# A change to a kernel

A Trainium2 kernel in raw Bass. Each change is traced through the code before it is run; then its result is given, and at the end why.

## The inputs

From the reference program:

~~~python
kernel_name = 'mk_gps_d1_gnn_r8_932bf4'
~~~

The reference program's inputs, by name, type and shape:

~~~text
x: float32 [6250, 256]
src: int32 [106250]
dst: int32 [106250]
edge_weight: float32 [106250]
L0_gnn_W1: float32 [256, 256]
L0_gnn_b1: float32 [256]
L0_gnn_W2: float32 [256, 256]
L0_gnn_b2: float32 [256]
L0_mix_Wqkv: float32 [256, 768]
L0_mix_Wout: float32 [256, 256]
L0_mix_gamma: float32 [256]
L0_ffn_Wr: float32 [256, 8]
L0_ffn_br: float32 [8]
L0_ffn_ln_g: float32 [8, 256]
L0_ffn_ln_b: float32 [8, 256]
L0_ffn_W1: float32 [8, 256, 1024]
L0_ffn_b1: float32 [8, 1024]
L0_ffn_W2: float32 [8, 1024, 256]
L0_ffn_b2: float32 [8, 256]
~~~

## The kernel

This version passes the check below. Parts that the changes do not touch are left out, as marked.

~~~python
import concourse.bass as bass
from concourse import mybir
from contextlib import ExitStack
F32 = mybir.dt.float32
F16 = mybir.dt.float16
I32 = mybir.dt.int32
U32 = mybir.dt.uint32
ALU = mybir.AluOpType
ACT = mybir.ActivationFunctionType
X = mybir.AxisListType.X
P = 128
N = 6250
D = 256
# ... lines 14 to 20 stand in the diff
PER_IT = 2 * HALF
EIT = -(-E // (P * PER_IT))
ET = EIT * PER_IT
EB = -(-ET // P)
GROUP = 4
W = 64
# ... lines 27 to 50 stand in the diff
                            gnn_W1, gnn_b1, gnn_W2, gnn_b2, Wqkv, Wout, gamma, Wr, br, out)
        with ExitStack() as part:
            experts(nc, part, banks, base, pid, ident, padrow, slots, ln_g, ln_b, ffn_W1, ffn_b1, ffn_W2, ffn_b2, out)
class Chain:
    def __init__(self, eng, sem, start=0):
        self.eng, self.sem, self.start, self.n = eng, sem, start, 0
    def did(self, ins):
        ins.then_inc(self.sem, 1)
        self.n += 1
    def settle(self):
        self.eng.wait_ge(self.sem, self.start + self.n)
# ... lines 62 to 64 left out
def nodes_and_edges(nc, part, banks, base, pid, ident, padrow, xn_table, slots, x, src, dst, edge_weight,
                    gnn_W1, gnn_b1, gnn_W2, gnn_b2, Wqkv, Wout, gamma, Wr, br, out):
    def sb(name, shape, dt=F32):
        return part.enter_context(nc.sbuf_tensor(name, shape, dt))
    def sem(name):
        return part.enter_context(nc.semaphore(name))
# ... lines 71 to 90 left out
    ends = sb("edge_ends", [P, 3, EB])
# ... lines 92 to 108 left out
    iota = sb("iota", [P, P])
# ... lines 110 to 113 left out
    zeros = sb("zeros", [P, D + KC])
# ... lines 115 to 123 left out
    brow = sb("brow", [1, 2, D])
# ... lines 125 to 131 stand in the diff
    xn_in = sb("xn_in", [P, D])
# ... lines 133 to 144 left out
    mv = sb("mv", [P, 3, 2])
# ... lines 146 to 148 left out
    rs = sb("rs", [P, 4])
# ... lines 150 to 152 left out
    x2n = sb("x2n", [P, D])
    x2T = sb("x2T", [P, KC, P])
    row = sb("row", [P, ROW])
    lg = sb("lg", [P, NEXP])
    top = sb("top", [P, NEXP])
    topi = sb("topi", [P, NEXP], U32)
    topf = sb("topf", [P, 2])
# ... lines 160 to 167 left out
    psT = banks[2]
# ... lines 169 to 175 left out
    s_const = sem("s_const")
# ... lines 177 to 203 left out
    s_got = [[sem(f"s_got{h}_{k}") for k in range(HALF)] for h in range(2)]
    s_mult = sem("s_mult")
    s_acc = sem("s_acc")
# ... lines 207 to 213 stand in the diff
    s_ckd = sem("s_ckd")
# ... lines 215 to 224 left out
    s_g = sem("s_g")
# ... lines 226 to 236 left out
    s_out = sem("s_out")
# ... lines 238 to 246 left out
    s_sc = [sem(f"s_sc{k}") for k in range(2)]
# ... lines 248 to 256 left out
    def _(sp):
# ... lines 258 to 264 left out
        sp.wait_ge(s_const, 3)
        sp.dma_start(xall[0:LAST, FULL, :], x[FULL * P:N, :]).then_inc(s_x[6], 16)
        with sp.Fori(0, 6) as g:
            for h in range(2):
                sp.wait_ge(s_xs, 2 * g + h + 1)
                sp.dma_start(xn_table[bass.ds((2 * g + h) * 4 * P, 4 * P), :].rearrange("(t p) d -> p t d", p=P),
                             xs[:, h, :, :]).then_inc(s_tab[h], 16)
                sp.wait_ge(s_tab[h], 16 * g + 16)
                sp.sem_inc(s_stored, 1)
# ... lines 274 to 280 stand in the diff
            sp.wait_ge(s_cT, t + 1)
            sp.dma_start(xin[0:rows, b, :], xn_table[bass.ds(t * P, rows), :]).then_inc(s_cl[b], 16)
        def xn_load(t):
            rows = rows_of(t)
            sp.wait_ge(s_nT, t + 1)
            sp.dma_start(xn_in[0:rows, :], xn_table[bass.ds(t * P, rows), :]).then_inc(s_nl, 16)
        def x_load(t):
            rows = rows_of(t)
            sp.wait_ge(s_x2free, t + 1)
            sp.dma_start(x_in[0:rows, :], x[bass.ds(t * P, rows), :]).then_inc(s_nlx, 16)
        def node_store(t):
            rows = rows_of(t)
# ... lines 293 to 300 stand in the diff
        with sp.Fori(0, FULL - 1) as t:
# ... lines 302 to 308 left out
        sp.wait_ge(s_out, 16 * NT + 16)
    @block.gpsimd
    def _(pool):
        def diagonal(buf, op, fill, pattern, mult, base_=0):
            return pool.affine_select(out=buf, in_=buf, compare_op=op, fill=fill, base=base_, pattern=pattern,
                                      channel_multiplier=mult)
        pool.memset(ident[:, :], 0.0).then_inc(s_gp, 1)
# ... lines 316 to 320 left out
        pool.iota(iota8[:, :], pattern=[[1, NEXP]], base=0, channel_multiplier=0,
                  allow_small_or_imprecise_dtypes=True).then_inc(s_gp, 1)
        pool.iota(base[:, :], pattern=[[CAP, NEXP]], base=0, channel_multiplier=0,
# ... lines 324 to 330 stand in the diff
                  allow_small_or_imprecise_dtypes=True).then_inc(s_gp, 1)
        pool.wait_ge(s_gp, 10)
        diagonal(ident[:, :], ALU.not_equal, 1.0, [[-1, P]], 1).then_inc(s_gp, 1)
        diagonal(tri[:, :], ALU.is_gt, 0.0, [[1, P]], -1).then_inc(s_gp, 1)
        view = first4[:, :].rearrange("p (g r) -> p g r", r=GROUP)
# ... lines 336 to 343 stand in the diff
        with pool.If(bad):
            with pool.Fori(0, ET) as t:
                pool.wait_ge(s_gi, t + 1)
                pool.sem_inc(s_hold, 1)
                pool.indirect_dma_start(out=got[0][:, 0, :], out_offset=None, in_=xn_table[:, :],
                                        in_offset=bass.IndirectOffsetOnAxis(ap=gidx[:, 0:1], axis=0)).then_inc(s_gg, 16)
        def gathers(i, h):
            pool.wait_ge(s_idx, 2 * i + h + 1)
            pool.sem_inc(s_hold, 1)
            for k in range(HALF):
                pool.indirect_dma_start(out=got[h][:, k, :], out_offset=None, in_=xn_table[:, :],
                                        in_offset=bass.IndirectOffsetOnAxis(ap=idx[h][:, k:k + 1], axis=0)
                                        ).then_inc(s_got[h][k], 16)
        def scatters(t):
            rows = rows_of(t)
            pool.wait_ge(s_slot, t + 2)
            pool.sem_inc(s_hold, 1)
            for k in range(2):
                pool.indirect_dma_start(out=slots[:, :], out_offset=bass.IndirectOffsetOnAxis(ap=slot[0:rows, k:k + 1], axis=0),
                                        in_=row[0:rows, :], in_offset=None).then_inc(s_sc[k], 16)
# ... lines 364 to 376 left out
    def _(act):
# ... lines 378 to 409 left out
        for c in range(KC):
            last = act.activation(xsT[:, 0, c, 0:P], banks[c][:, 0:P], ACT.Copy)
        last.then_inc(s_xsT, 1)
        for m, wt in enumerate((w1T, w2T)):
            act.wait_ge(s_wt, m + 1)
# ... lines 415 to 421 stand in the diff
        def context_exp(t, h):
# ... lines 423 to 436 left out
        def node(n, m):
# ... lines 438 to 455 left out
            for k in range(3):
                act.wait_ge(s_v, 3 * n + k + 1)
                act.activation(sd[r, k + 1:k + 2], mv[r, k, 1:2], ACT.Sqrt, bias=eps[r, 0:1]).then_inc(s_sd, 1)
                if k == 1:
                    act.wait_ge(s_x2T, n + 1)
                    act.activation(x2T[:, :, 0:rows], banks[7][:, 0:256].rearrange("p (c n) -> p c n", c=KC)[:, :, 0:rows],
                                   ACT.Copy).then_inc(s_x2Tc, 1)
# ... lines 463 to 472 left out
    def _(dve):
# ... lines 474 to 476 left out
        dve.memset(xall[:, FULL, :], 0.0).then_inc(s_const, 1)
# ... lines 478 to 485 stand in the diff
        LB = ET - (EB - 1) * P
# ... lines 487 to 501 left out
        dve.reduce_max(badc[:, :], ends[:, :, :].rearrange("p k b -> p (k b)"), axis=X).then_inc(s_bad, 1)
# ... lines 503 to 589 left out
        GPH = HALF // GROUP
# ... lines 591 to 595 left out
        def hots(i, h, ks=range(HALF)):
# ... lines 597 to 603 left out
        def adds(i, h):
            dve.wait_ge(s_mult, 2 * i + h + 1)
            stage(i + 1, h)
            if h == 0:
                dve.load(d0, dst0[0:1, bass.ds(i * 2 * GPH, 2 * GPH)])
            for g in range(GPH):
                dve.wait_ge(s_acc, 2 * GPH + (2 * i + h) * GPH + g)
                first = dve.snap(d0[h * GPH + g], min_val=0, max_val=N - 1)
                view = acc[:, :, bass.ds(first, W)]
                dve.tensor_tensor(view, view, psE[h][:, g * KC * W:(g + 1) * KC * W].rearrange("p (c w) -> p c w", c=KC),
                                  ALU.add).then_inc(s_acc, 1)
# ... lines 615 to 617 left out
        def keys_values(t, h):
# ... lines 619 to 621 left out
            dve.tensor_tensor(ek[r, h, :], psKV[h][r, 0:D], kmaxb[r, :], ALU.subtract)
            dve.tensor_scalar(v[r, h, :], psKV[h][r, D:2 * D], 0.0, None, op0=ALU.add).then_inc(s_ckd, 1)
# ... lines 624 to 632 stand in the diff
        with dve.Fori(0, CTX_IT - 1) as i:
# ... lines 634 to 639 left out
        def node_front(n, i):
# ... lines 641 to 644 left out
            dve.wait_ge(s_acc, 2 * GPH + 2 * GPH * (EIT if i is None else i))
            dve.scalar_tensor_tensor(out=sT[:, :, 0:rows], in0=nT[:, :, 0:rows], scalar=1.0,
                                     in1=acc[:, :, bass.ds(n * P, rows)], op0=ALU.add, op1=ALU.mult).then_inc(s_sT, 1)
# ... lines 648 to 650 left out
            ch.did(dve.reduce_max(hd[r, 0, :], q8, axis=X))
            fill(i, 1, (4,))
# ... lines 653 to 658 stand in the diff
            dve.tensor_tensor(qn8, eq8, hd[r, 2, :].unsqueeze(2).to_broadcast([rows, HEADS, DH]), ALU.mult).then_inc(s_qn, 1)
            dve.wait_ge(s_gr, n + 2)
            dve.scalar_tensor_tensor(out=gl[r, :], in0=gr[r, :], scalar=0.2, in1=gr[r, :], op0=ALU.mult, op1=ALU.max).then_inc(s_lk, 1)
            assert ch.n == FRONT, ch.n
        def node_back(n, i):
# ... lines 664 to 668 left out
            dve.bn_aggr(mv[r, 0, :], bn[r, 0, :]).then_inc(s_v, 1)
# ... lines 670 to 706 left out
            dve.bn_aggr(mv[r, 2, :], bn[r, 2, :]).then_inc(s_v, 1)
            assert ch.n == BACK, ch.n
        def router_top(m, i):
# ... lines 710 to 719 left out
            ch.settle()
            dve.tensor_tensor(gt[r, 0:1], top[r, 1:2], top[r, 0:1], ALU.subtract).then_inc(s_d, 1)
# ... lines 722 to 732 stand in the diff
            ch.settle()
            dve.tensor_tensor(oh[r, 2, :], oh[r, 0, :], oh[r, 1, :], ALU.add).then_inc(s_both, 1)
            fill(i, 1, (3,))
            return ch
# ... lines 737 to 742 stand in the diff
            ch.did(dve.tensor_tensor(rk[r, :], banks[7][r, 264:264 + NEXP], base[r, :], ALU.add))
            ch.settle()
            ch.did(dve.reciprocal(gt[r, 3:4], gt[r, 2:3]))
# ... lines 746 to 759 left out
        def node(i, n, m):
# ... lines 761 to 764 left out
            node_front(n, i)
# ... lines 766 to 775 stand in the diff
        dve.wait_ge(s_cc, NT + 2)
        one(dve.reciprocal(ksum[:, :], psC[:, D:D + KC]))
        one(dve.tensor_scalar(ksum[:, :], ksum[:, :], float(DH) ** -0.5, None, op0=ALU.mult))
# ... lines 779 to 796 left out
    def _(pe):
# ... lines 798 to 804 stand in the diff
        pe.sem_inc(s_stored, 2)
# ... lines 806 to 810 left out
        pe.wait_ge(s_const, 10)
# ... lines 812 to 823 left out
        mm(banks[6][:, 0:P], badc[:, 0:1].to_broadcast([P, P]), ident[:, :], True, True).then_inc(s_badb, 1)
# ... lines 825 to 868 left out
        def edges(i, q):
            h, g = divmod(q, HALF // GROUP)
            if g == 0:
                pe.wait_ge(s_acc, (2 * i + h + 1) * (HALF // GROUP))
                pe.wait_ge(s_hot, 2 * i + h + 1)
            for k in range(g * GROUP, (g + 1) * GROUP):
                pe.wait_ge(s_got[h][k], 16 * i + 16)
                for c in range(KC):
                    last = mm(psE[h][:, (g * KC + c) * W:(g * KC + c + 1) * W], got[h][:, k, c * P:(c + 1) * P],
                              hot[h][:, k, :], g == 0 and k == 0 and c == 0, k == HALF - 1 and c == KC - 1,
                              skip_group_check=True)
            if k == HALF - 1:
                last.then_inc(s_mult, 1)
        def ctx_T(t, b, loads):
            h, rows = b % 2, rows_of(t)
            pe.wait_ge(s_cl[b], 16 * loads)
            pe.wait_ge(s_cx, t + 1)
            for k in range(KC):
                last = pe.transpose(psTc[h][:, k * P:k * P + rows], xin[0:rows, b, k * P:(k + 1) * P], ident[0:rows, 0:rows])
            last.then_inc(s_cT, 1)
# ... lines 889 to 902 left out
            last.then_inc(s_cc, 1)
# ... lines 904 to 912 stand in the diff
        mm(psC[:, 0:D + KC], zeros[:, 0:P], zeros[:, 0:D + KC], True, False, skip_group_check=True)
        ctx_T(0, 0, 1)
        ctx_T(1, 1, 1)
# ... lines 916 to 952 left out
        def node_mix(n):
            rows = rows_of(n)
            pe.wait_ge(s_qTc, n + 1)
            for c in range(KC):
                last = mm(banks[6][0:rows, 0:D], qT[:, c, 0:rows], M[:, c, :], c == 0, c == KC - 1)
            last.then_inc(s_mix, 1)
# ... lines 959 to 970 left out
        def ranks(m):
            rows = rows_of(m)
            pe.wait_ge(s_both, m + 1)
            mm(banks[7][0:rows, 264:264 + NEXP], tri[0:rows, 0:rows], oh[0:rows, 2, :], True, True)
# ... lines 975 to 991 stand in the diff
            node(i, i - (CTX_IT + 1), i - (CTX_IT + 2))
# ... lines 993 to 996 left out
def experts(nc, part, banks, base, pid, ident, padrow, slots, ln_g, ln_b, ffn_W1, ffn_b1, ffn_W2, ffn_b2, out):
    def sb(name, shape, dt=F32):
        return part.enter_context(nc.sbuf_tensor(name, shape, dt))
# ... lines 1000 to 1044 stand in the diff
    s_w1s = sem("f_w1s")
    s_hi = sem("f_hi")
    s_hi2 = sem("f_hi2")
    s_lo = sem("f_lo")
    s_pb = sem("f_pb")
    s_pi = sem("f_pi")
    s_pad = sem("f_pad")
    s_tab = sem("f_tab")
    s_padded = sem("f_padded")
    s_xe = [sem(f"f_xe{h}") for h in range(2)]
    s_hold = sem("f_hold")
    s_T = sem("f_T")
    s_xh = sem("f_xh")
    s_xl = sem("f_xl")
    s_H = sem("f_H")
    s_gelu = sem("f_gelu")
    s_hh = sem("f_hh")
    s_hl = sem("f_hl")
    s_Y = sem("f_Y")
    s_y1 = sem("f_y1")
    s_gt = sem("f_gt")
# ... lines 1066 to 1072 stand in the diff
        sp.dma_start(grow[:, 0, :], ln_g).then_inc(s_b, 16)
        sp.dma_start(grow[:, 1, :], ln_b).then_inc(s_b, 16)
        sp.dma_start(b1raw[:, :], ffn_b1).then_inc(s_b, 16)
        sp.dma_start(b2[:, :], ffn_b2.rearrange("e d -> (e d)").partition_broadcast(P)).then_inc(s_b, 16)
# ... lines 1077 to 1140 stand in the diff
            tile(2 * i + 1, 1)
    @block.vector
    def _(dve):
# ... lines 1144 to 1169 stand in the diff
        ch(dve.tensor_copy(b1[:, :].rearrange("p (e c) -> p e c", c=HC),
                           banks[0][:, 32:96].rearrange("p (c e) -> p e c", c=HC)))
# ... lines 1172 to 1246 stand in the diff
                pe.transpose(banks[0][:, (2 * k + c) * NEXP:(2 * k + c + 1) * NEXP], grow[:, k, c * P:(c + 1) * P], ident[0:NEXP, 0:NEXP])
        for c in range(HC):
            last = pe.transpose(banks[0][:, 32 + c * NEXP:32 + (c + 1) * NEXP], b1raw[:, c * P:(c + 1) * P], ident[0:NEXP, 0:NEXP])
# ... lines 1250 to 1259 stand in the diff
        def transposes(j, h, i):
# ... lines 1261 to 1306 stand in the diff
_PAD = {'src': 0, 'dst': N - 1, 'edge_weight': 0}
def kernel(**inputs):
# ... lines 1309 to 1313 left out
    arrays, args = {}, []
    for name in _INS:
        a = _np.ascontiguousarray(inputs[name])
        if name in _PAD:
# ... lines 1318 to 1324 stand in the diff
~~~

## The check

Each version is built for the chip and then run in the instruction-level simulator with its race detector on. The run must end, and the outputs must be finite and agree with the reference within bounds. A version can fail by a data race, a semaphore race, a deadlock, NaN or inf, wrong values, a read of memory that it has not written, or a refusal by the build. The simulator fills memory that was never written with NaN and refuses most reads of bytes that still belong to an earlier tile.

## Change 1, to the kernel above

~~~diff
--- before.py
+++ after.py
@@ -14,7 +14,7 @@
 KC = D // P
 NT = -(-N // P)
 FULL = N // P
-LAG = 8
+LAG = 6
 LAST = N - FULL * P
 E = 106250
 HALF = 8
@@ -27,24 +27,25 @@
 ACCN = NT * P + W
 HEADS = 8
 DH = D // HEADS
-CTX = 4
+CTX = 8
 CTX_IT = FULL // CTX
+XB = 4
 NEXP = 8
 H = 1024
 HC = H // P
-CAP = NT * P + P
+CAP = NT * P + 2 * P
 ROW = D + 4
-SLOT_TILES = 2 * (-(-(2 * N // P + NEXP) // 2))
+PAIRS = 2 * (-(-(2 * N // (2 * P) + NEXP) // 2))
 WSCALE = 64.0
 def program(nc, x, src, dst, edge_weight, gnn_W1, gnn_b1, gnn_W2, gnn_b2, Wqkv, Wout, gamma,
             Wr, br, ln_g, ln_b, ffn_W1, ffn_b1, ffn_W2, ffn_b2, out):
     xn_table = nc.dram_tensor("xn_table", (N, D), F32, kind="Internal").ap()
-    slots = nc.dram_tensor("slots", (NEXP * CAP + P, ROW), F32, kind="Internal").ap()
+    slots = nc.dram_tensor("slots", (NEXP * CAP + 2 * P, ROW), F32, kind="Internal").ap()
     with ExitStack() as ctx:
         base = ctx.enter_context(nc.sbuf_tensor("base", [P, NEXP], F32))
         pid = ctx.enter_context(nc.sbuf_tensor("pid", [P, 1], F32))
         ident = ctx.enter_context(nc.sbuf_tensor("ident", [P, P], F32))
-        padrow = ctx.enter_context(nc.sbuf_tensor("padrow", [P, ROW], F32))
+        padrow = ctx.enter_context(nc.sbuf_tensor("padrow", [P, 2, ROW], F32))
         banks = [ctx.enter_context(nc.psum_tensor(f"bank{i}", [P, 512], F32)) for i in range(8)]
         with ExitStack() as part:
             nodes_and_edges(nc, part, banks, base, pid, ident, padrow, xn_table, slots, x, src, dst, edge_weight,
@@ -125,7 +126,7 @@
     bsum = sb("bsum", [1, D])
     br_row = sb("br_row", [1, NEXP])
     gam = sb("gam", [P, D])
-    xin = sb("xin", [P, CTX, D])
+    xin = sb("xin", [P, XB, D])
     xT = sb("xT", [P, 2, KC, P])
     ek = sb("ek", [P, 2, D])
     v = sb("v", [P, 2, D])
@@ -207,7 +208,7 @@
     s_hold = sem("s_hold")
     s_holdv, s_holdp = sem("s_holdv"), sem("s_holdp")
     s_gi, s_gg, s_gm, s_gd, s_gc = (sem(f"s_general{i}") for i in range(5))
-    s_cl = [sem(f"s_cl{b}") for b in range(CTX)]
+    s_cl = [sem(f"s_cl{b}") for b in range(XB)]
     s_cT = sem("s_cT")
     s_cx = sem("s_cx")
     s_ckv = sem("s_ckv")
@@ -274,7 +275,7 @@
         sp.wait_ge(s_xs, 13)
         sp.dma_start(xn_table[FULL * P:N, :], xs[0:LAST, 0, 0, :]).then_inc(s_tab[0], 16)
         sp.wait_ge(s_tab[0], 16 * 7)
-        sp.dma_start(out[N:N + P, :], zeros[:, 0:D]).then_inc(s_out, 16)
+        sp.dma_start(out[N:N + 2 * P, :].rearrange("(a p) d -> p a d", p=P), zeros[:, 0:D].unsqueeze(1).to_broadcast([P, 2, D])).then_inc(s_out, 16)
         sp.sem_inc(s_table, 1)
         def context_load(t, b):
             rows = rows_of(t)
@@ -293,8 +294,8 @@
             sp.wait_ge(s_x2, t + 1)
             sp.dma_start(out[bass.ds(t * P, rows), :], x2[0:rows, :]).then_inc(s_out, 16)
         with sp.Fori(0, CTX_IT) as i:
-            for b in range(CTX):
-                context_load(i * CTX + b, b)
+            for c in range(CTX):
+                context_load(i * CTX + c, c % XB)
         context_load(FULL, 0)
         xn_load(0)
         x_load(0)
@@ -324,7 +325,7 @@
                   allow_small_or_imprecise_dtypes=True).then_inc(s_gp, 1)
         pool.iota(floor_[:, :], pattern=[[P, EB]], base=0, channel_multiplier=1,
                   allow_small_or_imprecise_dtypes=True).then_inc(s_gp, 1)
-        pool.iota(padrow[:, D:D + 1], pattern=[[0, 1]], base=N, channel_multiplier=1,
+        pool.iota(padrow[:, :, D], pattern=[[P, 2]], base=N, channel_multiplier=1,
                   allow_small_or_imprecise_dtypes=True).then_inc(s_gp, 1)
         pool.memset(first4[:, :], 1.0).then_inc(s_gp, 1)
         pool.iota(tokens[:, :], pattern=[[P, NT]], base=0, channel_multiplier=1,
@@ -336,8 +337,7 @@
         diagonal(view, ALU.is_equal, 0.0, [[-GROUP, P // GROUP], [0, GROUP]], 1).then_inc(s_gp, 1)
         pool.wait_ge(s_const, 10)
         for k in range(2):
-            r = slice(k * P // 2, (k + 1) * P // 2)
-            pool.dma_start(slots[NEXP * CAP + k * P // 2:NEXP * CAP + (k + 1) * P // 2, :], padrow[r, :]).then_inc(s_sc[k], 16)
+            pool.dma_start(slots[NEXP * CAP + k * P:NEXP * CAP + (k + 1) * P, :], padrow[:, k, :]).then_inc(s_sc[k], 16)
         pool.wait_ge(s_flag, 1)
         pool.wait_ge(s_table, 1)
         bad = pool.value_load(flag[0:1, 0:1], min_val=0, max_val=1)
@@ -415,7 +415,7 @@
             act.activation(wt[:, :, :].rearrange("p c n -> p (c n)"), banks[4 + m][:, :], ACT.Copy).then_inc(s_wtc, 1)
         def context_copy(t, h):
             rows = rows_of(t)
-            act.wait_ge(s_cT, t + CTX + 1)
+            act.wait_ge(s_cT, t + XB + 1)
             act.wait_ge(s_ckv, t + 1)
             act.activation(xT[:, h, :, 0:rows], psTc[h][:, 0:256].rearrange("p (c n) -> p c n", c=KC)[:, :, 0:rows],
                            ACT.Copy).then_inc(s_cx, 1)
@@ -478,8 +478,8 @@
         dve.memset(ones[:, :], 1.0).then_inc(s_const, 1)
         dve.memset(zeros[:, :], 0.0).then_inc(s_const, 1)
         dve.memset(eps[:, :], 1e-5).then_inc(s_const, 1)
-        dve.memset(padrow[:, 0:D], 0.0).then_inc(s_const, 1)
-        dve.memset(padrow[:, D + 1:ROW], 0.0).then_inc(s_const, 1)
+        dve.memset(padrow[:, :, 0:D], 0.0).then_inc(s_const, 1)
+        dve.memset(padrow[:, :, D + 1:ROW], 0.0).then_inc(s_const, 1)
         dve.memset(bd[:, :, :], 0.0).then_inc(s_const, 1)
         for buf in (srcT, dstT, wT):
             dve.memset(buf[:, ET:ET + PER_IT], 0.0).then_inc(s_const, 1)
@@ -624,9 +624,9 @@
         def context_iteration(i):
             hots(i, 1)
             for c in range(CTX):
-                if c % 2:
-                    adds(i, c // 2)
-                if c == 1:
+                if c % 4 == 3:
+                    adds(i, c // 4)
+                if c == 3:
                     hots(i + 1, 0)
                 keys_values(i * CTX + c + 1, (c + 1) % 2)
         keys_values(0, 0)
@@ -653,6 +653,8 @@
             ch.settle()
             dve.tensor_tensor(qs8, q8, hd[r, 0, :].unsqueeze(2).to_broadcast([rows, HEADS, DH]), ALU.subtract).then_inc(s_qs, 1)
             fill(i, 1, (5, 6, 7))
+            if i is not None:
+                adds(i, 0)
             dve.wait_ge(s_eq, n + 1)
             ch(dve.reduce_sum(hd[r, 1, :], eq8, axis=X))
             ch(dve.reciprocal(hd[r, 2, :], hd[r, 1, :]))
@@ -722,11 +724,7 @@
             ch.did(dve.max_index(topi[r, :], top[r, :], lg[r, :]))
             fill(i, 1, (1,))
             ch.settle()
-            ch.did(dve.tensor_copy(topf[r, :], topi[r, 0:2]))
-            for k in range(2):
-                dve.wait_ge(s_sc[k], 16 * m + 16)
-            ch.did(dve.tensor_scalar(row[r, 0:D], x2n[r, :], mv[r, 2, 0:1], rs[r, 3:4], op0=ALU.subtract, op1=ALU.mult))
-            ch.settle()
+            ch(dve.tensor_copy(topf[r, :], topi[r, 0:2]))
             ch.did(dve.tensor_scalar(oh[r, 0, :], iota8[r, :], topf[r, 0:1], None, op0=ALU.is_equal))
             ch.did(dve.tensor_scalar(oh[r, 1, :], iota8[r, :], topf[r, 1:2], None, op0=ALU.is_equal))
             fill(i, 1, (2,))
@@ -737,6 +735,9 @@
         def router_slots(m, ch):
             rows = rows_of(m)
             r = slice(0, rows)
+            for k in range(2):
+                dve.wait_ge(s_sc[k], 16 * m + 16)
+            ch.did(dve.tensor_scalar(row[r, 0:D], x2n[r, :], mv[r, 2, 0:1], rs[r, 3:4], op0=ALU.subtract, op1=ALU.mult))
             dve.wait_ge(s_ed, m + 1)
             ch.did(dve.tensor_scalar(gt[r, 2:3], gt[r, 1:2], 1.0, None, op0=ALU.add))
             dve.wait_ge(s_rank, m + 1)
@@ -766,10 +767,8 @@
             if m is not None:
                 router_slots(m, ch)
             if i is not None:
-                adds(i, 0)
+                adds(i, 1)
             node_back(n, None if i is None else i + 1)
-            if i is not None:
-                adds(i, 1)
         hots(CTX_IT, 1)
         adds(CTX_IT, 0)
         hots(CTX_IT + 1, 0)
@@ -798,7 +797,7 @@
         def mm(o, lhsT, rhs, start, stop, **kw):
             return pe.matmul(o, lhsT, rhs, start=start, stop=stop, **kw)
         pe.sem_inc(s_kT, 2)
-        pe.sem_inc(s_cT, CTX)
+        pe.sem_inc(s_cT, XB)
         pe.sem_inc(s_ckv, 2)
         pe.sem_inc(s_cc, 2)
         pe.sem_inc(s_nT, 1)
@@ -904,9 +903,10 @@
         def context_iteration(i):
             for c in range(CTX):
                 t = i * CTX + c
-                edges(i, c)
+                if c % 2 == 0:
+                    edges(i, c // 2)
                 if not (isinstance(t, int) and t + 2 > FULL):
-                    ctx_T(t + 2, (c + 2) % CTX, i + 1 + (c + 2) // CTX)
+                    ctx_T(t + 2, (c + 2) % XB, i * (CTX // XB) + (c + 2) // XB + 1)
                 ctx_sum(t, c % 2)
                 ctx_kv(t + 1, (c + 1) % 2)
         pe.wait_ge(s_wtc, 3)
@@ -975,17 +975,16 @@
             mm(banks[7][:, 272:272 + NEXP], ones[0:rows, :], oh[0:rows, 2, :], True, True).then_inc(s_rank, 1)
         def node(i, n, m):
             node_in(n)
+            if i is not None:
+                edges(i, 0)
+                edges(i, 1)
             if m is not None:
                 ranks(m)
-            if i is not None:
-                edges(i, 0)
             node_mid(n)
-            if i is not None:
-                edges(i, 1)
-            node_mix(n)
             if i is not None:
                 edges(i, 2)
                 edges(i, 3)
+            node_mix(n)
             node_logits(n)
         node(CTX_IT + 1, 0, None)
         with pe.Fori(CTX_IT + 2, EIT) as i:
@@ -1000,45 +999,49 @@
     def sem(name):
         return part.enter_context(nc.semaphore(name))
     W1N, W2N = KC * H, HC * D
+    NP = -(-N // (2 * P))
     w1h, w1l = (sb(n, [P, NEXP * W1N], F16) for n in ("w1h", "w1l"))
     w2h, w2l = (sb(n, [P, NEXP * W2N], F16) for n in ("w2h", "w2l"))
-    w1s = sb("w1s", [P, W1N])
-    w2s = sb("w2s", [P, W2N])
+    stage0 = sb("stage0", [P, W1N + W2N])
+    h32 = sb("h32", [P, 2, HC, 2 * P])
+    stages = [stage0[:, :], h32[:, :, :, :].rearrange("p h c n -> p (h c n)")]
+    w1s = [st[:, 0:W1N] for st in stages]
+    w2s = [st[:, W1N:W1N + W2N] for st in stages]
     gT = sb("gT", [P, KC, NEXP])
     bT = sb("bT", [P, KC, NEXP])
-    grow = sb("grow", [NEXP, 2, D])
-    b1raw = sb("b1raw", [NEXP, H])
     b1 = sb("b1", [P, NEXP * HC])
     b2 = sb("b2", [P, NEXP * D])
     cnt = sb("cnt", [P, NEXP])
     tiles = sb("tiles", [P, NEXP])
     ends = sb("ends", [P, NEXP])
-    ks = sb("ks", [P, NT])
-    big = sb("big", [P, NEXP, SLOT_TILES])
-    js = sb("js", [P, SLOT_TILES])
-    ej = sb("ej", [P, SLOT_TILES])
-    sj = sb("sj", [P, SLOT_TILES])
-    ro = sb("ro", [P, SLOT_TILES])
-    roff = sb("roff", [P, SLOT_TILES], I32)
-    eidx = sb("eidx", [P, SLOT_TILES], I32)
+    ks = sb("ks", [P, NP])
+    big = sb("big", [P, NEXP, PAIRS])
+    js = sb("js", [P, PAIRS])
+    ej = sb("ej", [P, PAIRS])
+    sj = sb("sj", [P, PAIRS])
+    ro = sb("ro", [P, PAIRS])
+    roff = sb("roff", [P, PAIRS], I32)
+    eidx = sb("eidx", [P, PAIRS], I32)
+    woff = sb("woff", [P, PAIRS], I32)
     reg0 = sb("reg0", [P, NEXP])
-    padf = sb("padf", [P, NEXP])
-    padi = sb("padi", [P, NEXP], I32)
-    xe = sb("xe", [P, 2, ROW])
-    xh, xl = (sb(n, [P, 2, KC, P], F16) for n in ("xh", "xl"))
-    h32 = sb("h32", [P, 2, HC, P])
-    hh, hl = (sb(n, [P, 2, HC, P], F16) for n in ("hh", "hl"))
+    padf = sb("padf", [P, 2, NEXP])
+    padi = sb("padi", [P, 2, NEXP], I32)
+    xe = sb("xe", [P, 2, 2, ROW])
+    xh, xl = (sb(n, [P, 2, KC, 2 * P], F16) for n in ("xh", "xl"))
+    hh, hl = (sb(n, [P, 2, HC, 2 * P], F16) for n in ("hh", "hl"))
     y = sb("y", [P, 2, D])
-    yg = sb("yg", [P, 2, D])
-    gates = sb("gates", [P, SLOT_TILES])
-    tokf = sb("tokf", [P, SLOT_TILES])
-    toki = [sb(f"toki{h}", [P, 1], I32) for h in range(2)]
+    yg = sb("yg", [P, 2, 2, D])
+    grow = y[0:NEXP, :, :]
+    b1raw = yg[0:NEXP, :, :, :].rearrange("e a b d -> e (a b d)")
+    gates = sb("gates", [P, PAIRS, 2])
+    tokf = sb("tokf", [P, PAIRS, 2])
+    toki = [sb(f"toki{h}", [P, 2], I32) for h in range(2)]
     psT = [banks[0], banks[7]]
-    psH = [[banks[1], banks[2]], [banks[3], banks[4]]]
+    psH = banks[1:5]
     psY = [banks[5], banks[6]]
     s_c = sem("f_c")
     s_ch = sem("f_ch")
-    s_l = [sem(f"f_l{i}") for i in range(2)]
+    s_l = [[sem(f"f_l{i}_{b}") for b in range(2)] for i in range(2)]
     s_b = sem("f_b")
     s_bT = sem("f_bT")
     s_bTc = sem("f_bTc")
@@ -1066,7 +1069,7 @@
     s_y = sem("f_y")
     s_add = sem("f_add")
     s_g = sem("f_g")
-    JT = SLOT_TILES // 2
+    JT = PAIRS // 2
     block = part.enter_context(nc.Block())
     @block.sync
     def _(sp):
@@ -1077,64 +1080,61 @@
         w1v = ffn_W1.rearrange("e (c p) h -> e p c h", p=P)
         w2v = ffn_W2.rearrange("e (c p) d -> e p c d", p=P)
         for e in range(NEXP):
-            if e:
-                sp.wait_ge(s_lo, e)
-            sp.dma_start(w1s[:, :].rearrange("p (c h) -> p c h", c=KC), w1v[e]).then_inc(s_l[0], 16)
-            sp.dma_start(w2s[:, :].rearrange("p (c d) -> p c d", c=HC), w2v[e]).then_inc(s_l[1], 16)
+            b = e % 2
+            if e >= 2:
+                sp.wait_ge(s_lo, e - 1)
+            sp.dma_start(w1s[b].rearrange("p (c h) -> p c h", c=KC), w1v[e]).then_inc(s_l[0][b], 16)
+            sp.dma_start(w2s[b].rearrange("p (c d) -> p c d", c=HC), w2v[e]).then_inc(s_l[1][b], 16)
         sp.wait_ge(s_tab, 1)
-        sp.wait_ge(s_padded, 16 * NEXP)
+        sp.wait_ge(s_padded, 32 * NEXP)
         with sp.Fori(0, JT) as i:
             for h in range(2):
                 j = 2 * i + h
                 r = sp.value_load(roff[0:1, bass.ds(j, 1)], min_val=0, max_val=NEXP * CAP)
                 sp.wait_ge(s_xl, j + 1)
-                sp.dma_start(xe[:, h, :], slots[bass.ds(r, P), :]).then_inc(s_xe[h], 16)
+                sp.dma_start(xe[:, h, :, :], slots[bass.ds(r, 2 * P), :].rearrange("(a p) d -> p a d", p=P)).then_inc(s_xe[h], 16)
     @block.gpsimd
     def _(pool):
-        pool.iota(ks[:, :], pattern=[[P, NT]], base=0, channel_multiplier=0,
+        pool.iota(ks[:, :], pattern=[[2 * P, NP]], base=0, channel_multiplier=0,
                   allow_small_or_imprecise_dtypes=True).then_inc(s_c, 1)
-        pool.iota(js[:, :], pattern=[[1, SLOT_TILES]], base=0, channel_multiplier=0,
+        pool.iota(js[:, :], pattern=[[1, PAIRS]], base=0, channel_multiplier=0,
                   allow_small_or_imprecise_dtypes=True).then_inc(s_c, 1)
         pool.iota(reg0[:, :], pattern=[[CAP, NEXP]], base=0, channel_multiplier=0,
                   allow_small_or_imprecise_dtypes=True).then_inc(s_c, 1)
         pool.wait_ge(s_pad, 1)
         for e in range(NEXP):
-            pool.indirect_dma_start(out=slots[:, :], out_offset=bass.IndirectOffsetOnAxis(ap=padi[:, e:e + 1], axis=0),
-                                    in_=padrow[:, :], in_offset=None).then_inc(s_padded, 16)
+            for a in range(2):
+                pool.indirect_dma_start(out=slots[:, :], out_offset=bass.IndirectOffsetOnAxis(ap=padi[:, a, e:e + 1], axis=0),
+                                        in_=padrow[:, a, :], in_offset=None).then_inc(s_padded, 16)
         with pool.Fori(0, JT) as i:
             for h in range(2):
                 j = 2 * i + h
                 pool.wait_ge(s_y, j + 3)
-                if h:
-                    pool.wait_ge(s_add, 32 * i + 16)
-                    pool.sem_inc(s_hold, 1)
-                else:
-                    pool.wait_ge(s_g, i + 1)
-                    pool.sem_inc(s_hold, 1)
-                pool.indirect_dma_start(out=out[:, :], out_offset=bass.IndirectOffsetOnAxis(ap=toki[h][:, 0:1], axis=0),
-                                        in_=yg[:, h, :], in_offset=None, compute_op=ALU.add).then_inc(s_add, 16)
-            pool.wait_ge(s_add, 32 * i + 32)
-            pool.sem_inc(s_g, 1)
+                pool.sem_inc(s_hold, 1)
+                for a in range(2):
+                    pool.indirect_dma_start(out=out[:, :], out_offset=bass.IndirectOffsetOnAxis(ap=toki[h][:, a:a + 1], axis=0),
+                                            in_=yg[:, h, a, :], in_offset=None, compute_op=ALU.add).then_inc(s_add, 16)
+                pool.wait_ge(s_add, 32 * j + 32)
+                pool.sem_inc(s_g, 1)
     @block.scalar
     def _(act):
         for e in range(NEXP):
+            b = e % 2
+            act.wait_ge(s_l[1][b], 16 * (e // 2) + 16)
+            act.activation(w2h[:, e * W2N:(e + 1) * W2N], w2s[b], ACT.Copy, scale=WSCALE).then_inc(s_hi2, 1)
             act.wait_ge(s_w1s, e + 1)
-            act.activation(w1h[:, e * W1N:(e + 1) * W1N], w1s[:, :], ACT.Copy).then_inc(s_hi, 1)
-            act.wait_ge(s_l[1], 16 * e + 16)
-            act.activation(w2h[:, e * W2N:(e + 1) * W2N], w2s[:, :], ACT.Copy, scale=WSCALE).then_inc(s_hi2, 1)
-        def gelu(j, h, m, e8):
-            act.wait_ge(s_H, 2 * j + 5 + m)
-            act.sem_inc(s_hold, 1)
-            for c in range(4):
-                last = act.activation(h32[:, h, 4 * m + c, :], psH[h][m][:, c * P:(c + 1) * P], ACT.Gelu,
-                                      bias=b1[:, bass.ds(e8 + (4 * m + c), 1)], scale=1.0 / WSCALE)
-            last.then_inc(s_gelu, 1)
+            act.activation(w1h[:, e * W1N:(e + 1) * W1N], w1s[b], ACT.Copy).then_inc(s_hi, 1)
         def tile(j, h):
             act.wait_ge(s_hl, j + 1)
             act.sem_inc(s_hold, 1)
             e8 = act.value_load(eidx[0:1, bass.ds(j, 1)], min_val=0, max_val=NEXP - 1) * HC
-            gelu(j, h, 0, e8)
-            gelu(j, h, 1, e8)
+            for q in range(4):
+                act.wait_ge(s_H, 4 * j + 5 + q)
+                act.sem_inc(s_hold, 1)
+                for c in range(2):
+                    last = act.activation(h32[:, h, 2 * q + c, :], psH[q][:, c * 2 * P:(c + 1) * 2 * P], ACT.Gelu,
+                                          bias=b1[:, bass.ds(e8 + (2 * q + c), 1)], scale=1.0 / WSCALE)
+                last.then_inc(s_gelu, 1)
         act.wait_ge(s_tab, 1)
         with act.Fori(0, JT) as i:
             tile(2 * i, 0)
@@ -1144,26 +1144,29 @@
         ch = Chain(dve, s_ch)
         dve.wait_ge(s_c, 3)
         ch(dve.tensor_tensor(cnt[:, :], base[:, :], reg0[:, :], ALU.subtract))
-        ch(dve.tensor_scalar(padf[:, :], base[:, :], pid[:, 0:1], None, op0=ALU.add))
-        dve.tensor_copy(padi[:, :], padf[:, :]).then_inc(s_pad, 1)
-        ch(dve.tensor_tensor(big[:, :, 0:NT], cnt[:, :].unsqueeze(2).to_broadcast([P, NEXP, NT]),
-                             ks[:, :].unsqueeze(1).to_broadcast([P, NEXP, NT]), ALU.is_gt))
-        ch(dve.reduce_sum(tiles[:, :], big[:, :, 0:NT], axis=X))
+        ch(dve.tensor_scalar(padf[:, 0, :], base[:, :], pid[:, 0:1], None, op0=ALU.add))
+        ch(dve.tensor_scalar(padf[:, 1, :], padf[:, 0, :], float(P), None, op0=ALU.add))
+        dve.tensor_copy(padi[:, :, :], padf[:, :, :]).then_inc(s_pad, 1)
+        ch(dve.tensor_tensor(big[:, :, 0:NP], cnt[:, :].unsqueeze(2).to_broadcast([P, NEXP, NP]),
+                             ks[:, :].unsqueeze(1).to_broadcast([P, NEXP, NP]), ALU.is_gt))
+        ch(dve.reduce_sum(tiles[:, :], big[:, :, 0:NP], axis=X))
         ch(dve.tensor_copy(ends[:, 0:1], tiles[:, 0:1]))
         for e in range(1, NEXP):
             ch(dve.tensor_tensor(ends[:, e:e + 1], ends[:, e - 1:e], tiles[:, e:e + 1], ALU.add))
-        ch(dve.tensor_tensor(big[:, :, :], js[:, :].unsqueeze(1).to_broadcast([P, NEXP, SLOT_TILES]),
-                             ends[:, :].unsqueeze(2).to_broadcast([P, NEXP, SLOT_TILES]), ALU.is_ge))
+        ch(dve.tensor_tensor(big[:, :, :], js[:, :].unsqueeze(1).to_broadcast([P, NEXP, PAIRS]),
+                             ends[:, :].unsqueeze(2).to_broadcast([P, NEXP, PAIRS]), ALU.is_ge))
         ch(dve.reduce_sum(ej[:, :], big[:, :, :].rearrange("p e j -> p j e"), axis=X))
-        ch(dve.tensor_tensor(big[:, :, :], big[:, :, :], tiles[:, :].unsqueeze(2).to_broadcast([P, NEXP, SLOT_TILES]), ALU.mult))
+        ch(dve.tensor_tensor(big[:, :, :], big[:, :, :], tiles[:, :].unsqueeze(2).to_broadcast([P, NEXP, PAIRS]), ALU.mult))
         ch(dve.reduce_sum(sj[:, :], big[:, :, :].rearrange("p e j -> p j e"), axis=X))
         ch(dve.tensor_tensor(sj[:, :], js[:, :], sj[:, :], ALU.subtract))
-        ch(dve.tensor_scalar(sj[:, :], sj[:, :], float(P), None, op0=ALU.mult))
+        ch(dve.tensor_scalar(sj[:, :], sj[:, :], float(2 * P), None, op0=ALU.mult))
         ch(dve.scalar_tensor_tensor(out=ro[:, :], in0=ej[:, :], scalar=float(CAP), in1=sj[:, :], op0=ALU.mult, op1=ALU.add))
         ch(dve.tensor_scalar(ro[:, :], ro[:, :], float(NEXP * CAP), None, op0=ALU.min))
         ch(dve.tensor_copy(roff[:, :], ro[:, :]))
         ch(dve.tensor_scalar(sj[:, :], ej[:, :], float(NEXP - 1), None, op0=ALU.min))
         ch(dve.tensor_copy(eidx[:, :], sj[:, :]))
+        ch(dve.tensor_scalar(sj[:, :], sj[:, :], float(W1N), None, op0=ALU.mult))
+        ch(dve.tensor_copy(woff[:, :], sj[:, :]))
         dve.wait_ge(s_bT, 1)
         ch(dve.tensor_copy(gT[:, :, :].rearrange("p c e -> p (c e)"), banks[0][:, 0:16]))
         ch(dve.tensor_copy(bT[:, :, :].rearrange("p c e -> p (c e)"), banks[0][:, 16:32]))
@@ -1172,75 +1175,77 @@
         dve.sem_inc(s_bTc, 1)
         for e in range(NEXP):
             dve.wait_ge(s_pb, e + 1)
-            ch(dve.tensor_tensor(b1[:, e * HC:(e + 1) * HC], b1[:, e * HC:(e + 1) * HC], banks[1][:, (e % 2) * HC:(e % 2) * HC + HC], ALU.add))
+            ch(dve.tensor_tensor(b1[:, e * HC:(e + 1) * HC], b1[:, e * HC:(e + 1) * HC], banks[1 + e % 2][:, 0:HC], ALU.add))
+            b = e % 2
             for c in range(KC):
-                last = dve.tensor_scalar(w1s[:, c * H:(c + 1) * H], w1s[:, c * H:(c + 1) * H], gT[:, c, e:e + 1], WSCALE,
+                last = dve.tensor_scalar(w1s[b][:, c * H:(c + 1) * H], w1s[b][:, c * H:(c + 1) * H], gT[:, c, e:e + 1], WSCALE,
                                          op0=ALU.mult, op1=ALU.mult)
             last.then_inc(s_w1s, 1)
+            dve.wait_ge(s_hi2, e + 1)
+            dve.scalar_tensor_tensor(out=w2l[:, e * W2N:(e + 1) * W2N], in0=w2s[b], scalar=WSCALE,
+                                     in1=w2h[:, e * W2N:(e + 1) * W2N], op0=ALU.mult, op1=ALU.subtract)
             dve.wait_ge(s_hi, e + 1)
-            dve.tensor_tensor(w1l[:, e * W1N:(e + 1) * W1N], w1s[:, :], w1h[:, e * W1N:(e + 1) * W1N], ALU.subtract)
-            dve.wait_ge(s_hi2, e + 1)
-            dve.scalar_tensor_tensor(out=w2l[:, e * W2N:(e + 1) * W2N], in0=w2s[:, :], scalar=WSCALE,
-                                     in1=w2h[:, e * W2N:(e + 1) * W2N], op0=ALU.mult, op1=ALU.subtract).then_inc(s_lo, 1)
+            dve.tensor_tensor(w1l[:, e * W1N:(e + 1) * W1N], w1s[b], w1h[:, e * W1N:(e + 1) * W1N], ALU.subtract).then_inc(s_lo, 1)
         dve.wait_ge(s_lo, NEXP)
         dve.sem_inc(s_tab, 1)
         dve.sem_inc(s_hl, 2)
         dve.sem_inc(s_y, 2)
         dve.sem_inc(s_H, 4)
-        dve.sem_inc(s_hh, 2)
-        def split_x(j, h):
-            dve.wait_ge(s_xe[h], 16 * (j // 2 if isinstance(j, int) else pair(j, h)) + 16)
-            dve.tensor_scalar(gates[:, bass.ds(j, 1)], xe[:, h, D + 1:D + 2], ej[:, bass.ds(j, 1)], None, op0=ALU.is_equal).then_inc(s_gt, 1)
-            dve.tensor_scalar(tokf[:, bass.ds(j, 1)], xe[:, h, D:D + 1], 0.0, None, op0=ALU.add)
-            dve.wait_ge(s_gt, j + 1)
-            dve.scalar_tensor_tensor(out=gates[:, bass.ds(j, 1)], in0=gates[:, bass.ds(j, 1)], scalar=xe[:, h, D + 3:D + 4],
-                                     in1=xe[:, h, D + 2:D + 3], op0=ALU.mult, op1=ALU.add)
+        def split_x(j, h, i):
+            dve.wait_ge(s_xe[h], 16 * i + 16)
+            g = gates[:, bass.ds(j, 1), :].rearrange("p a b -> p (a b)")
+            dve.tensor_scalar(g, xe[:, h, :, D + 1], ej[:, bass.ds(j, 1)], None, op0=ALU.is_equal).then_inc(s_gt, 1)
+            dve.tensor_scalar(tokf[:, bass.ds(j, 1), :].rearrange("p a b -> p (a b)"), xe[:, h, :, D], 0.0, None, op0=ALU.add)
+            dve.wait_ge(s_gt, 2 * j + 1)
+            dve.tensor_tensor(g, g, xe[:, h, :, D + 3], ALU.mult).then_inc(s_gt, 1)
             dve.wait_ge(s_T, j + 3)
-            dve.wait_ge(s_H, 2 * j + 2)
-            dve.tensor_copy(xh[:, h, :, :].rearrange("p c n -> p (c n)"), psT[h][:, 0:256]).then_inc(s_xh, 1)
+            dve.wait_ge(s_H, 4 * j + 1)
+            dve.tensor_copy(xh[:, h, :, :].rearrange("p c n -> p (c n)"), psT[h][:, :]).then_inc(s_xh, 1)
+            dve.wait_ge(s_gt, 2 * j + 2)
+            dve.tensor_tensor(g, g, xe[:, h, :, D + 2], ALU.add)
             dve.wait_ge(s_xh, j + 1)
-            dve.tensor_tensor(xl[:, h, :, :].rearrange("p c n -> p (c n)"), psT[h][:, 0:256],
+            dve.tensor_tensor(xl[:, h, :, :].rearrange("p c n -> p (c n)"), psT[h][:, :],
                               xh[:, h, :, :].rearrange("p c n -> p (c n)"), ALU.subtract).then_inc(s_xl, 1)
-        at = [None, None]
-        def pair(j, h):
-            return at[h]
         def split_h(j, h):
             dve.wait_ge(s_Y, j + 1)
-            for m in range(2):
-                dve.wait_ge(s_gelu, 2 * j + m + 5)
-                dve.tensor_copy(hh[:, h, 4 * m:4 * m + 4, :], h32[:, h, 4 * m:4 * m + 4, :]).then_inc(s_hh, 1)
-                dve.wait_ge(s_hh, 2 * j + m + 3)
-                last = dve.tensor_tensor(hl[:, h, 4 * m:4 * m + 4, :], h32[:, h, 4 * m:4 * m + 4, :], hh[:, h, 4 * m:4 * m + 4, :], ALU.subtract)
+            for q in range(4):
+                two_ = slice(2 * q, 2 * q + 2)
+                dve.wait_ge(s_gelu, 4 * j + q + 5)
+                dve.tensor_copy(hh[:, h, two_, :], h32[:, h, two_, :]).then_inc(s_hh, 1)
+                dve.wait_ge(s_hh, 4 * j + q + 1)
+                last = dve.tensor_tensor(hl[:, h, two_, :], h32[:, h, two_, :], hh[:, h, two_, :], ALU.subtract)
             last.then_inc(s_hl, 1)
-        def gated(j, h, i):
+        def gated(j, h):
             e = dve.value_load(eidx[0:1, bass.ds(j, 1)], min_val=0, max_val=NEXP - 1)
+            dve.wait_ge(s_y, j + 2)
             dve.wait_ge(s_Y, j + 3)
-            dve.scalar_tensor_tensor(out=y[:, h, :], in0=psY[h][:, 0:D], scalar=1.0 / WSCALE,
-                                     in1=b2[:, bass.ds(e * D, D)], op0=ALU.mult, op1=ALU.add).then_inc(s_y1, 1)
+            dve.scalar_tensor_tensor(out=y[:, :, :], in0=psY[h][:, :].rearrange("p (a d) -> p a d", a=2), scalar=1.0 / WSCALE,
+                                     in1=b2[:, bass.ds(e * D, D)].unsqueeze(1).to_broadcast([P, 2, D]),
+                                     op0=ALU.mult, op1=ALU.add).then_inc(s_y1, 1)
             dve.wait_ge(s_y1, j + 1)
-            dve.wait_ge(s_g, i + 1)
-            dve.tensor_scalar(toki[h][:, :], tokf[:, bass.ds(j, 1)], 0.0, None, op0=ALU.add)
-            dve.tensor_scalar(yg[:, h, :], y[:, h, :], gates[:, bass.ds(j, 1)], None, op0=ALU.mult).then_inc(s_y, 1)
-        split_x(0, 0)
-        split_x(1, 1)
+            dve.wait_ge(s_g, j + 1)
+            dve.tensor_scalar(toki[h][:, :], tokf[:, bass.ds(j, 1), :].rearrange("p a b -> p (a b)"), 0.0, None, op0=ALU.add)
+            for a in range(2):
+                last = dve.tensor_scalar(yg[:, h, a, :], y[:, a, :], gates[:, bass.ds(j, 1), a], None, op0=ALU.mult)
+            last.then_inc(s_y, 1)
+        split_x(0, 0, 0)
+        split_x(1, 1, 0)
         split_h(0, 0)
         with dve.Fori(0, JT - 1) as i:
-            at[0] = i + 1
-            split_x(2 * i + 2, 0)
+            split_x(2 * i + 2, 0, i + 1)
             split_h(2 * i + 1, 1)
-            gated(2 * i, 0, i)
-            at[1] = i + 1
-            split_x(2 * i + 3, 1)
+            gated(2 * i, 0)
+            split_x(2 * i + 3, 1, i + 1)
             split_h(2 * i + 2, 0)
-            gated(2 * i + 1, 1, i)
-        split_h(SLOT_TILES - 1, 1)
-        gated(SLOT_TILES - 2, 0, JT - 1)
-        gated(SLOT_TILES - 1, 1, JT - 1)
+            gated(2 * i + 1, 1)
+        split_h(PAIRS - 1, 1)
+        gated(PAIRS - 2, 0)
+        gated(PAIRS - 1, 1)
     @block.tensor
     def _(pe):
         pe.sem_inc(s_T, 2)
         pe.sem_inc(s_Y, 2)
-        pe.sem_inc(s_g, 1)
+        pe.sem_inc(s_g, 2)
         pe.wait_ge(s_b, 64)
         for c in range(KC):
             for k in range(2):
@@ -1250,10 +1255,10 @@
         last.then_inc(s_bT, 1)
         pe.wait_ge(s_bTc, 1)
         for e in range(NEXP):
-            pe.wait_ge(s_l[0], 16 * e + 16)
+            pe.wait_ge(s_l[0][e % 2], 16 * (e // 2) + 16)
             for c in range(HC):
                 for k in range(KC):
-                    last = pe.matmul(banks[1][:, (e % 2) * HC + c:(e % 2) * HC + c + 1], w1s[:, k * H + c * P:k * H + (c + 1) * P],
+                    last = pe.matmul(banks[1 + e % 2][:, c:c + 1], w1s[e % 2][:, k * H + c * P:k * H + (c + 1) * P],
                                      bT[:, k, e:e + 1], start=k == 0, stop=k == KC - 1)
             last.then_inc(s_pb, 1)
         pe.wait_ge(s_tab, 1)
@@ -1261,46 +1266,53 @@
             pe.wait_ge(s_xe[h], 16 * i + 16)
             pe.wait_ge(s_xl, j + 1)
             for c in range(KC):
-                last = pe.transpose(psT[h][:, c * P:(c + 1) * P], xe[:, h, c * P:(c + 1) * P], ident[:, :])
+                for a in range(2):
+                    last = pe.transpose(psT[h][:, (2 * c + a) * P:(2 * c + a + 1) * P], xe[:, h, a, c * P:(c + 1) * P], ident[:, :])
             last.then_inc(s_T, 1)
-        def up(j, h, between=None):
-            e = pe.value_load(eidx[0:1, bass.ds(j, 1)], min_val=0, max_val=NEXP - 1) * W1N
-            pe.wait_ge(s_gelu, 2 * j + 2)
+        def up(j, h, e, between=None):
             pe.wait_ge(s_xl, j + 3)
-            for m in range(2):
-                for c in range(4):
+            for q in range(4):
+                pe.wait_ge(s_gelu, 4 * j + q + 1)
+                for c in range(2):
                     first = True
                     for k in range(KC):
-                        at = bass.ds(e + (k * H + (4 * m + c) * P), P)
+                        at = bass.ds(e + (k * H + (2 * q + c) * P), P)
                         for w, xp in ((w1h, xh), (w1h, xl), (w1l, xh)):
-                            last = pe.matmul(psH[h][m][:, c * P:(c + 1) * P], w[:, at], xp[:, h, k, :], start=first,
+                            last = pe.matmul(psH[q][:, c * 2 * P:(c + 1) * 2 * P], w[:, at], xp[:, h, k, :], start=first,
                                              stop=k == KC - 1 and w is w1l)
                             first = False
                 last.then_inc(s_H, 1)
-                if between and m == 0:
+                if between and q == 2:
                     between()
-        def down(j, h):
-            e = pe.value_load(eidx[0:1, bass.ds(j, 1)], min_val=0, max_val=NEXP - 1) * W2N
+        def down(j, h, e):
             pe.wait_ge(s_hl, j + 3)
             pe.wait_ge(s_y, j + 1)
-            for c in range(HC):
-                at = bass.ds(e + c * D, D)
-                for hp, w in ((hh, w2h), (hh, w2l), (hl, w2h)):
-                    last = pe.matmul(psY[h][:, 0:D], hp[:, h, c, :], w[:, at], start=c == 0 and hp is hh and w is w2h,
-                                     stop=c == HC - 1 and hp is hl)
+            for a in range(2):
+                for c in range(HC):
+                    at = bass.ds(e + c * D, D)
+                    for hp, w in ((hh, w2h), (hh, w2l), (hl, w2h)):
+                        last = pe.matmul(psY[h][:, a * D:(a + 1) * D], hp[:, h, c, a * P:(a + 1) * P], w[:, at],
+                                         start=c == 0 and hp is hh and w is w2h, stop=c == HC - 1 and hp is hl)
             last.then_inc(s_Y, 1)
         pe.sem_inc(s_xl, 2)
         pe.sem_inc(s_gelu, 4)
+        starts = [pe.alloc_register(f"weights{k}") for k in range(3)]
+        def weights_of(j, count):
+            pe.load(starts[0:count], woff[0:1, bass.ds(j, count)])
+            return [pe.snap(s, min_val=0, max_val=(NEXP - 1) * W1N) for s in starts[0:count]]
         transposes(0, 0, 0)
-        up(0, 0, lambda: transposes(1, 1, 0))
+        e = weights_of(0, 1)
+        up(0, 0, e[0], lambda: transposes(1, 1, 0))
         with pe.Fori(0, JT - 1) as i:
-            up(2 * i + 1, 1, lambda: transposes(2 * i + 2, 0, i + 1))
-            down(2 * i, 0)
-            up(2 * i + 2, 0, lambda: transposes(2 * i + 3, 1, i + 1))
-            down(2 * i + 1, 1)
-        up(SLOT_TILES - 1, 1)
-        down(SLOT_TILES - 2, 0)
-        down(SLOT_TILES - 1, 1)
+            e = weights_of(2 * i, 3)
+            up(2 * i + 1, 1, e[1], lambda: transposes(2 * i + 2, 0, i + 1))
+            down(2 * i, 0, e[0])
+            up(2 * i + 2, 0, e[2], lambda: transposes(2 * i + 3, 1, i + 1))
+            down(2 * i + 1, 1, e[1])
+        e = weights_of(PAIRS - 2, 2)
+        up(PAIRS - 1, 1, e[1])
+        down(PAIRS - 2, 0, e[0])
+        down(PAIRS - 1, 1, e[1])
 _INS = ['x', 'src', 'dst', 'edge_weight', 'L0_gnn_W1', 'L0_gnn_b1', 'L0_gnn_W2', 'L0_gnn_b2', 'L0_mix_Wqkv',
         'L0_mix_Wout', 'L0_mix_gamma', 'L0_ffn_Wr', 'L0_ffn_br', 'L0_ffn_ln_g', 'L0_ffn_ln_b', 'L0_ffn_W1',
         'L0_ffn_b1', 'L0_ffn_W2', 'L0_ffn_b2']
@@ -1318,7 +1330,7 @@
             a = _np.pad(a, (0, ET * P - E), constant_values=_PAD[name])
         arrays[f"in_{name}_dram"] = a
         args.append(nc.dram_tensor(f"in_{name}_dram", a.shape, _mybir.dt.from_np(a.dtype), kind="ExternalInput").ap())
-    args.append(nc.dram_tensor("out_0_dram", (N + P, D), _mybir.dt.float32, kind="ExternalOutput").ap())
+    args.append(nc.dram_tensor("out_0_dram", (N + 2 * P, D), _mybir.dt.float32, kind="ExternalOutput").ap())
     program(nc, *args)
     r = _run(nc, [arrays], core_ids=[0])
     return r.results[0]["out_0_dram"][:N]
~~~

### Trace

1. Hunks in order.
- Constants: `LAG` 6, `CTX` 8, `XB` 4, `CAP` = 6528, `PAIRS`; `slots`, `out` and `padrow` doubled to 2P pad rows.
- `xin`, `s_cl`, `s_cT` credits sized by `XB`; context loops on SP, ACT, DVE and PE re-indexed.
- DVE node: `adds(i, 0)` moves into `node_front`, `adds(i, 1)` moves before `node_back`, the `row` write moves into `router_slots`; PE `edges` reordered.
- Experts: double-staged weights (`stage0`, alias of `h32`), `grow` and `b1raw` alias `y` and `yg`, pairs of 256 rows, `psH = banks[1:5]`, new `woff`, new counts on `s_l`, `s_padded`, `s_add`, `s_g`, `s_H`, `s_gelu`, `s_hh`, `s_gt`.

2. Numbers. NT = 49, FULL = 48, LAST = 106, EIT = ceil(106250/2048) = 52. CTX_IT goes from 12 to 6. PAIRS = 2·ceil((12500//256 + 8)/2) = 56, JT = 28, NP = 25. At most 48 + 8 pairs are needed, so 56 suffices.

3. Edge iteration count. The PE loop `Fori(CTX_IT + 2, EIT)` calls `node(i, i - (CTX_IT + 1), ...)`. Before: i = 14..51, n = 1..38, and ten tiles remain. After: i = 8..51, n = 1..44, and four remain (45..48). The tail, lines 993 to 996, is left out.

4. `LAG`. It falls to 6 while nodes start six iterations earlier relative to the edges. `node_front` waits `s_acc >= 2*GPH + 2*GPH*i`, meaning all edges before iteration i are added. With n = i − 7, node n needs its edges inside 2048·(n+7). An average tile has 17·128 = 2176 edges, so tile 44 needs about 45·2176 = 97920 against 2048·51 = 104448 available. Tile 0 needs 2176 against 14336. There is margin. The use of `LAG` and the `bad` test lie in left-out lines.

5. Context loads. SP tile t, buffer c % 4, waits `s_cT >= t + 1` with 4 credits, so the transpose of t − 4 is done. PE `ctx_T(t+2, (c+2)%4, 2i + (c+2)//4 + 1)`: i = 0, c = 2 gives tile 4, buffer 0, second load, count 2. c = 6 gives tile 8, count 3. i = 5, c = 6 gives tile 48, buffer 0, count 13 = 48/4 + 1. ACT waits `t + XB + 1`, matching the credits.

6. Context interleave. PE `edges(i,0)` at c = 0, `(i,1)` at c = 2 (signals `s_mult`), `(i,2)` at c = 4, `(i,3)` at c = 6. DVE `adds(i,0)` at c = 3 and `adds(i,1)` at c = 7 follow their producers. `edges(i+1,0)` waits `s_acc >= (2i+3)·2`, which is 4 credits plus the adds through (i,0), and `s_hot` from `hots(i+1,0)` at c = 3. No cycle forms.

7. Node order. PE `edges(i,2)` needs `hots(i,1)`, filled through `fill(i, 1, (5, 6, 7))` in `node_front`, before `dve.wait_ge(s_eq, ...)`. Those fills precede anything needing `node_mix`. `edges(i,0)` needs `hots(i,0)`, filled in `node_back(n-1, i)`. `adds(i,0)` after the fill needs only `edges(i,1)`, which precedes `ranks` and `node_mid`. The `sT` read of `acc` and the later DVE write are on one engine, separated by `ch.settle()`. Lines 760 to 765 are partly left out.

8. Moved `row` write. It reads `x2n`, `mv[r,2]`, `rs[r,3]` of tile m in `router_slots`, after `node_front(n)` and before `node_back(n)`, which writes `mv[r, 2, :]` later on the same engine. The chain count of m keeps one `did` for the copy and one for `row`. The `s_sc` waits move with the write. The writer of `x2n` is left out.

9. Expert SBUF, bytes per partition. Weights 4·32768 = 131072; `stage0` 16384; `h32` 16384; `b1` 256; `b2` 8192; `big` 1792; seven [P,56] tables 1568; `xe` 4160; `xh`,`xl` 4096; `hh`,`hl` 16384; `y` 2048; `yg` 4096; `gates`,`tokf` 896; small ones (gT, bT 128; cnt, tiles, ends, reg0 128; ks 100; padf, padi 128; toki 16) 500. Subtotal 207828. Outer: 32 + 4 + 512 + 2080 = 2628. Total 210456. The Trainium skill, "SBUF — State Buffer", gives about 208 KiB = 212992 usable, leaving about 2.5 KiB for alignment of some 35 tensors. It fits narrowly.

10. Weight staging. SP waits `s_lo >= e − 1` before reusing stage e % 2, and `s_lo` sits on the last DVE reader. PE's read of `w1s` precedes DVE's scaling through `s_pb`. Is the PSUM write `banks[1 + e%2]` ordered after DVE's read for e − 2? PE waits `s_l[0][b]`, whose DMA waited on `s_lo`, which closes it. Gelu writes into `h32` follow `s_tab`, issued after `s_lo >= NEXP`.

11. Aliases. `grow` and `b1raw` are read by PE before `s_bT`; DVE waits `s_bT` long before writing `y` or `yg`.

12. `s_H` and `xh`. With 4 credits, up(k) finishes at 4k + 8. `split_x(j)` overwrites `xh[h]`, last read by up(j−2), finished at 4j. The wait `4j + 1` covers it and needs q = 0 of up(j−1). For j = 1 that is 5, met by up(0), q = 0. `transposes(j)` comes at q = 2 of up(j−1). Can up(j−1) reach q = 2 without DVE? It needs `s_xl >= j + 2` (split_x(j−1)) and gelu(j−2), whose `s_hl >= j − 1` is met earlier. No cycle.

13. `psH`. up(j) bank q waits `s_gelu >= 4j + q + 1`, which with 4 credits is gelu(j−1, q). ACT waits `4j + 5 + q`, which is up(j, q). Each bank holds two groups in sequence; the first finishes before the second `start`, and the Trainium skill, "PSUM — Partial Sum Buffer", states that only bits are cleared, not data. `psY` behaves likewise.

14. `s_hh` lost its 2 credits and the wait became `4j + q + 1`, consistent. `s_gt` counts two per pair.

15. Scatter-add. Two accumulating DMAs per pair, a = 0 and 1, run together. One expert's rows hold distinct tokens, and pad tokens are N + p + 128a. Can a row with pad a = 0 and another collide? Pad rows sit at cnt + p + 128a with token N + the offset from cnt, all distinct. So the bytes are disjoint, but both instructions name `out[:, :]`; how the detector treats that is not shown. `s_add >= 32j + 32` waits for both, and the next pair issues after it. `gated(j)` waits `s_g >= j + 1` with 2 credits, the scatter of j − 2. Surplus pairs read rows `NEXP*CAP`.. +256, written in step 1's pad hunk. Pad rows reach at most 6250 + 255 < 6528.

16. `s_y >= j + 2` orders the single `y` after gated(j−1). `woff` serves both weights since W1N = W2N = 2048. PE register loads follow `s_tab`.

17. Forecast. No printed count disagrees. The riskiest new access is the pair of concurrent accumulates into `out`, closed by distinct tokens from `padrow[:, :, D]` and by `s_add >= 32*j + 32`. The tight SBUF total and the unseen tail and `LAG` lines remain possible causes. A pass is expected.

Verdict before the run: it passes the check (chance of passing: 62 in 100).

### Result

The version passed the check.

## Why change 1 passed

A near version failed with a data race:

~~~text
PsumBankConflict: PSUM bank conflict (core 0): DVE READ(bank1) and the earlier PE WRITE(bank1) both use PSUM bank 1, partitions 0-31, and nothing orders them: the earlier instruction is PE instruction #3266 and engine DVE is only synchronized with PE instructions through #3257.
Prior Instruction I-4048 :  PE Matmult out=[dt.float32@bank1_set+12:[[512, 128], [1, 1]]] in=[dt.float32@bT_set+1:[[16, 128], [1, 1]], dt.float32@h32_set+512:[[4096, 128], [1, 128]]] start_tensor_calc=True stop_tensor_calc=False tile_size=(128, 128) tile_position=(0, 0) 
[cut]
~~~

From that version to this one:

~~~diff
--- before.py
+++ after.py
@@ -1176,5 +1176,5 @@
         for e in range(NEXP):
             dve.wait_ge(s_pb, e + 1)
-            ch(dve.tensor_tensor(b1[:, e * HC:(e + 1) * HC], b1[:, e * HC:(e + 1) * HC], banks[1][:, (e % 2) * HC:(e % 2) * HC + HC], ALU.add))
+            ch(dve.tensor_tensor(b1[:, e * HC:(e + 1) * HC], b1[:, e * HC:(e + 1) * HC], banks[1 + e % 2][:, 0:HC], ALU.add))
             b = e % 2
             for c in range(KC):
@@ -1218,4 +1218,5 @@
         def gated(j, h):
             e = dve.value_load(eidx[0:1, bass.ds(j, 1)], min_val=0, max_val=NEXP - 1)
+            dve.wait_ge(s_y, j + 2)
             dve.wait_ge(s_Y, j + 3)
             dve.scalar_tensor_tensor(out=y[:, :, :], in0=psY[h][:, :].rearrange("p (a d) -> p a d", a=2), scalar=1.0 / WSCALE,
@@ -1258,5 +1259,5 @@
             for c in range(HC):
                 for k in range(KC):
-                    last = pe.matmul(banks[1][:, (e % 2) * HC + c:(e % 2) * HC + c + 1], w1s[e % 2][:, k * H + c * P:k * H + (c + 1) * P],
+                    last = pe.matmul(banks[1 + e % 2][:, c:c + 1], w1s[e % 2][:, k * H + c * P:k * H + (c + 1) * P],
                                      bT[:, k, e:e + 1], start=k == 0, stop=k == KC - 1)
             last.then_inc(s_pb, 1)
~~~

The weak place is the bias fold in `experts`: PE writes PSUM, DVE adds it into `b1`. The original kernel used `banks[1]` for every expert, protected by `sp.wait_ge(s_lo, e)`: expert e's weights, hence PE's matmuls, followed DVE's work on e − 1. Double staging weakens this to `sp.wait_ge(s_lo, e - 1)` for e ≥ 2, so PE can write expert e + 1 while DVE reads expert e.

The near version kept both in bank 1 at different columns. The message's matmul is expert 1 (`bT_set+1`; stage 1 aliases `h32`), c = 4 (`h32_set+512`, column 8 + 4 = 12), its ninth matmul, and 3266 − 3257 = 9. The read is likely expert 0's add after `s_pb >= 1`.

The rule is in the Trainium skill, "PSUM — Partial Sum Buffer": two engines on one bank and quadrant collide even at disjoint columns, with an error and wrong reads. The message agrees.

`banks[1 + e % 2]` separates neighbouring experts. Reuse at distance two is ordered: `pe.wait_ge(s_l[0][e % 2], 16 * (e // 2) + 16)` waits for a load issued after `s_lo >= e - 1`, which DVE raises after expert e − 2's add. On a chip: not run.

The trace in hindsight. Step 10 decided it: it followed `banks[1 + e % 2]` back through `s_l[0][b]` to `s_lo`. It tested only reuse by e − 2 and did not state that experts e and e + 1 overlap, which is why two banks are needed. Step 17 ranked the paired accumulates as riskiest; the near run failed at the bank instead. Steps 3, 4, 7 and 8 and the `s_acc` credits in step 6 rested on left-out lines. The pass settles, for the build and the simulator with these inputs, the 210456-byte SBUF total, the tail, `LAG`, and the detector's treatment of the two scatters into `out[:, :]`.

To carry over. When a staging buffer is doubled and the producer's wait moves back one trip, list what the old wait also ordered, and check that PE's write for trip e + 1 and another engine's read for trip e, where nothing else orders them, fall in different PSUM banks or quadrants; different columns of one bank do not separate them.
